# A change to a kernel

A Trainium2 kernel in raw Bass. Each change is traced through the code before it is run; then its result is given, and at the end why.

## The inputs

The reference program's inputs, by name, type and shape:

~~~text
x: float32 [8, 256, 128]
ctx_1024: float32 [8, 256, 128]
L0_attn_w_qkv: float32 [384, 128]
L0_attn_b_qkv: float32 [384]
L0_attn_w_out: float32 [128, 128]
L0_attn_b_out: float32 [128]
L0_xattn_gamma_x: float32 [128]
L0_xattn_beta_x: float32 [128]
L0_xattn_gamma_l: float32 [128]
L0_xattn_beta_l: float32 [128]
L0_xattn_Wq: float32 [128, 512]
L0_xattn_Wkv: float32 [128, 1024]
L0_xattn_Wo: float32 [512, 128]
L0_ffn_router_w: float32 [8, 128]
L0_ffn_W1: float32 [8, 128, 512]
L0_ffn_b1: float32 [8, 512]
L0_ffn_W2: float32 [8, 512, 128]
L0_ffn_b2: float32 [8, 128]
~~~

## The kernel

This version passes the check below. Parts that the changes do not touch are left out, as marked.

~~~python
import math
from contextlib import ExitStack
import numpy as np
import concourse.bass as bass
from concourse import mybir
ALU = mybir.AluOpType
ACT = mybir.ActivationFunctionType
AX = mybir.AxisListType.X
F32 = mybir.dt.float32
F16 = mybir.dt.float16
BF16 = mybir.dt.bfloat16
I32 = mybir.dt.int32
P = 128
NB, S, D = 8, 256, 128
NT = NB * S // P
NH, DH = 16, 8
XH, XD = 8, 64
INNER = XH * XD
KC = 2 * S // P
NE, FF = 8, 512
FC = FF // P
# ... lines 22 to 29 left out
def shape_constants():
    c = np.zeros((P, C_END), np.float32)
    c[:, C_ID:C_ID + P] = np.eye(P)
    half = XD // 2
# ... lines 34 to 45 left out
class Step:
    def __init__(self, t=None, r=None):
        self.t = t
        if r is None:
            self.f, self.a, self.b, self.c = t + 1, t, t - 1, t - 2
            self.F, self.A, self.B, self.C = (0 <= n < NB for n in (t + 1, t, t - 1, t - 2))
        else:
            self.f, self.a, self.b, self.c = r + 3, r + 2, r + 1, r
            self.F = self.A = self.B = self.C = True
            self.t = None
# ... lines 56 to 67 stand in the diff
        u += ["oT", "att"] * self.A + ["pT3", "o2T0", "o2T1", "xo"] * self.B
        return u
    def use(self, name):
        here = self.uses()
        at = here.index(name)
        bank = at % 2
        local = at // 2
        def rises(t):
            n = len(Step(t).uses())
            return (n + 1 - bank) // 2
        if self.t is not None:
            return bank, sum(rises(t) for t in range(-1, self.t)) + local
        before = sum(rises(t) for t in range(-1, 2))
        return bank, self.r * rises(2) + (before + local)
def each_step(engine, body):
    for t in (-1, 0, 1):
        body(Step(t))
    with engine.Fori(0, 5) as r:
        body(Step(r=r))
    for t in (7, 8, 9):
        body(Step(t))
def wait(engine, sem, value):
    if not isinstance(value, int) or value > 0:
        engine.wait_ge(sem, value)
def build(nc, x, ctx_in, wqkv, bqkv, wout, bout, gam, wq, wk, wks, wv, wo, wr, w1, b1, w2, b2, cst, sel, out):
    ctx = ExitStack()
    with ctx:
        def sb(name, shape, dt=F32):
            return ctx.enter_context(nc.sbuf_tensor(name, shape, dt))
        def pb(name, shape, dt=F32):
            return ctx.enter_context(nc.psum_tensor(name, shape, dt))
        def sem(name):
            return ctx.enter_context(nc.semaphore(name))
        xs = sb("xs", [P, NT, D])
        cx = sb("cx", [P, NT, D])
        vall = sb("vall", [P, NT, D])
        y3 = vall
        yT = cx[:, :, :].rearrange("p t d -> p (t d)")
# ... lines 106 to 110 left out
        gam_s = sb("gam_s", [P, 4])
        wq_s = sb("wq_s", [P, INNER])
        wk_s = sb("wk_s", [P, INNER])
        wks_s = sb("wks_s", [P, INNER])
        wv_s = sb("wv_s", [P, INNER])
# ... lines 116 to 132 left out
        mv2 = sb("mv2", [P, 4, 2])
        var4 = sb("var4", [P, 4])
        lv4 = sb("lv4", [P, 4])
        rs4 = sb("rs4", [P, 4])
        xn = sb("xn", [P, 2, D])
        xnT = sb("xnT", [P, S])
        qk = sb("qk", [P, 2, 2 * D])
        ss = sb("ss", [P, 2, 2, NH])
        l2 = sb("l2", [P, 2, 2, NH])
        qn = sb("qn", [P, 2, 2, D])
        sq = qn[:, :, :, :].rearrange("p k c d -> p k (c d)")
# ... lines 144 to 146 left out
        X = sb("X", [P, NH, 2, S])
        L = sb("L", [P, NH, 2, S])
        ncol = sb("ncol", [P, NH, 2])
        rcol = sb("rcol", [P, NH, 2])
        vp = sb("vp", [P, NH, 2, DH + 2])
        aoT = sb("aoT", [P, 4, S])
        den = sb("den", [P, 2, NH])
        rden = sb("rden", [P, 2, NH])
        o = sb("o", [P, 2, D])
        oT = sb("oT", [P, S])
        cn = sb("cn", [P, 2, D])
        cT = sb("cT", [P, S])
# ... lines 159 to 172 stand in the diff
        mT = sb("mT", [XH, S], BF16)
        E = sb("E", [P, 2, KC, S])
        sel_f = E[:, :, :, :].rearrange("p a b c -> p (a b c)")[0:XH, 0:XH * P]
        rpv = sb("rpv", [P, 2, 4])
        oh = sb("oh", [XD + 1, 4, S])
        o2 = sb("o2", [P, 2, INNER])
        o2T = sb("o2T", [P, 4, S])
        yn = sb("yn", [P, 2, D])
        yTs = sb("yTs", [P, S])
        Xf = X[:, :, :, :].rearrange("p a b c -> p (a b c)")
        w1_s = Xf[:, 0:NE * FF].rearrange("p (e f) -> p e f", e=NE)
        w2_s = Xf[:, NE * FF:2 * NE * FF].rearrange("p (e c d) -> p e c d", e=NE, c=FC)
# ... lines 185 to 188 left out
        G = Lf[:, 2 * NT * P:4 * NT * P].bitcast(BF16).rearrange("p (r q) -> p r q", r=4)
        o2f = o2[:, :, :].rearrange("p a b -> p (a b)")
        probs, tmp8, hot = (o2f[:, n * NT * NE:(n + 1) * NT * NE].rearrange("p (t e) -> p t e", t=NT) for n in range(3))
        hotb = o2f[:, 768:768 + NT * NE // 2].bitcast(BF16).rearrange("p (t e) -> p t e", t=NT)
        dest = o2f[:, 832:832 + NT].bitcast(I32)
        r16 = o2f[:, 848:848 + 6 * NT].rearrange("p (n t) -> p n t", n=6)
        eqd = o2f[:, 512:512 + 2 * P].rearrange("p (r q) -> p r q", r=2)
        zero = aoT[:, :, :].rearrange("p g q -> p (g q)")[:, 0:CAP]
# ... lines 197 to 204 stand in the diff
        psW = pb("psW", [P, 2, 512])
        psC = pb("psC", [P, 2, 512])
        psS = pb("psS", [P, KC, S])
        psA = pb("psA", [P, 512])
        psP = pb("psP", [P, 512])
        psAg = psA[:, :].rearrange("p (g q) -> p g q", g=2)
        psPh = psP[:, :].rearrange("p (h q) -> p h q", h=2)
        ring = [psC[:, 0, :], psC[:, 1, :], psS[:, 0:2, :].rearrange("p a b -> p (a b)"),
                psS[:, 2:4, :].rearrange("p a b -> p (a b)")]
        psR = psA[:, 0:NT * NE].rearrange("p (t e) -> p t e", t=NT)
        x_loaded, ctx_loaded, attn_w_loaded = sem("x_loaded"), sem("ctx_loaded"), sem("attn_w_loaded")
        xattn_w_loaded, exp_b_loaded, exp_w_loaded = sem("xattn_w_loaded"), sem("exp_b_loaded"), sem("exp_w_loaded")
        dve_consts = sem("dve_consts")
        x_var_ready, x_rs_ready = sem("x_var_ready"), sem("x_rs_ready")
        work_filled = [sem(f"work_filled{n}") for n in range(2)]
        work_read = [sem(f"work_read{n}") for n in range(2)]
        xn_ready, ss_ready, l2_ready, stack_ready = sem("xn_ready"), sem("ss_ready"), sem("l2_ready"), sem("stack_ready")
        cos_done, clip_done, ln_done, diff_done = sem("cos_done"), sem("clip_done"), sem("ln_done"), sem("diff_done")
        act_chain, kern_done, vp_ready, av_done = sem("act_chain"), sem("kern_done"), sem("vp_ready"), sem("av_done")
        ao_stored, o_ready, oh_stored = sem("ao_stored"), sem("o_ready"), sem("oh_stored")
# ... lines 225 to 231 stand in the diff
        zeroed, scattered = sem("zeroed"), sem("scattered")
        xin_loaded = [sem(f"xin_loaded{n}") for n in range(4)]
        xinT_filled, xinT_ready = sem("xinT_filled"), sem("xinT_ready")
        h_filled, h_stored, y_filled, y_stored = sem("h_filled"), sem("h_stored"), sem("y_filled"), sem("y_stored")
        gathered, final_ready, out_done = sem("gathered"), sem("final_ready"), sem("out_done")
        y_saved = [sem(f"y_saved{n}") for n in range(2)]
        block = ctx.enter_context(nc.Block())
        def W(s, name):
            bank, n = s.use(name)
            return bank, n, psW[:, bank, :]
        blocks = [(0, blk) for blk in range(4)] + [(e, 0) for e in range(1, NE)]
        def store_hidden(eng, m, first):
# ... lines 244 to 247 left out
            for c in range(first, FC, 2):
                eng.wait_ge(h_filled, FC * m + c + 1)
                dst, src, bias = hT[m % 2][:, c, 0:width], ring[c][:, 0:width], b1_s[:, e, c:c + 1]
                if first == 0:
                    eng.activation(dst, src, ACT.Relu, bias=bias).then_inc(h_even, 1)
                else:
                    eng.tensor_scalar(dst, src, bias, 0.0, ALU.add, ALU.max).then_inc(h_odd, 1)
        h_even, h_odd = sem("h_even"), sem("h_odd")
        ybank = [psP[:, :], psW[:, 1, :]]
        @block.sync
        def _(sp):
            sp.dma_start(xs[:, :, :], x.rearrange("(t p) d -> p t d", p=P)).then_inc(x_loaded, 16)
            for dst, src in ((cst_s, cst), (wqkv_s, wqkv), (bqkv_s, bqkv), (wout_s, wout), (bout_s, bout)):
                sp.dma_start(dst[:, :], src).then_inc(attn_w_loaded, 16)
            sp.dma_start(cx[:, :, :], ctx_in.rearrange("(t p) d -> p t d", p=P)).then_inc(ctx_loaded, 16)
            for dst, src in ((gam_s, gam), (wk_s, wk), (wks_s, wks), (wv_s, wv), (wq_s, wq), (sel_f, sel), (wr_s, wr)):
                sp.dma_start(dst if dst is sel_f else dst[:, :], src).then_inc(xattn_w_loaded, 16)
            sp.dma_start(wo_s[:, :, :], wo.rearrange("(c p) d -> p c d", p=P)).then_inc(xattn_w_loaded, 16)
            sp.dma_start(b1_s[:, :, :], b1.rearrange("p (e c) -> p e c", e=NE)).then_inc(exp_b_loaded, 16)
            sp.dma_start(b2_s[:, :], b2).then_inc(exp_b_loaded, 16)
            sp.wait_ge(dve_consts, 1)
# ... lines 269 to 290 stand in the diff
                if e > 4:
                    sp.wait_ge(xinT_filled, e - 4)
                row = (e - 1) * CAP
                sp.dma_start(xin[:, r, 0:2, :], x_slots[row:row + 2 * P, :].rearrange("(c p) d -> p c d", p=P))\
                  .then_inc(xin_loaded[r], 16)
                sp.dma_start(xin[0:CAP - 2 * P, r, 2, :], x_slots[row + 2 * P:row + CAP, :]).then_inc(xin_loaded[r], 16)
            for e in range(1, NE):
                r = e % 2
                sp.wait_ge(y_stored, 4 + e)
# ... lines 300 to 302 left out
                sp.dma_start(y_slots[row + 2 * P:row + CAP, :], yo[0:CAP - 2 * P, r, 2, :]).then_inc(y_saved[r], 16)
            out_v = out.rearrange("(t p) d -> p t d", p=P)
            for n in range(4):
                sp.wait_ge(final_ready, n + 1)
                sp.dma_start(out_v[:, 4 * n:4 * n + 4, :], xs[:, 4 * n:4 * n + 4, :]).then_inc(out_done, 16)
            sp.wait_ge(out_done, 64)
            for r in range(2):
                sp.wait_ge(y_saved[r], 32 * len(range(r or 2, NE, 2)))
            sp.wait_ge(zeroed, 16 * 7)
# ... lines 312 to 323 stand in the diff
            for t in range(NT):
                pool.indirect_dma_start(x_slots, bass.IndirectOffsetOnAxis(ap=dest[:, t:t + 1], axis=0),
                                        y3[:, t, :], None, bounds_check=SLOTS - 1, oob_is_err=False)\
                    .then_inc(scattered, 16)
            for r in range(2):
                pool.wait_ge(y_saved[r], 32 * len(range(r or 2, NE, 2)))
            pool.wait_ge(y_stored, 4)
            for t in range(NT):
                pool.indirect_dma_start(res[:, t, :], None, y_slots,
                                        bass.IndirectOffsetOnAxis(ap=dest[:, t:t + 1], axis=0),
                                        bounds_check=SLOTS - 1, oob_is_err=False).then_inc(gathered, 16)
        @block.scalar
        def _(act):
# ... lines 337 to 341 left out
            def head(s, h):
                act.wait_ge(scores_done, s.b * XH + h + 1)
                wait(act, pv_done, s.b * XH + h - 1)
                act.activation(E[:, h % 2, :, :], psS[:, :, :], ACT.Exp).then_inc(exps_done, 1)
            def store_head(s, h):
                act.wait_ge(pv_done, s.b * XH + h + 1)
                if h >= 4:
                    bank, u, _ = W(s, f"pT{h // 2 - 2}")
                    act.wait_ge(work_filled[bank], u + 1)
                act.activation(oh[:, h % 4, :], psPh[0:XD + 1, h % 2, :], ACT.Copy).then_inc(oh_stored, 1)
            def inv_std(c, var, rs, value):
                act.wait_ge(var, value)
                act.activation(lv4[:, c:c + 2], var4[:, c:c + 2], ACT.Ln)
# ... lines 355 to 367 stand in the diff
                        act.wait_ge(clip_done, s.a * 8 + 2 * g + 2)
                        act.activation(L[:, hs, :, :], X[:, hs, :, :], ACT.Ln, bias=1.0)
                        act.activation(X[:, hs, :, :], X[:, hs, :, :], ACT.Ln, bias=1.0, scale=-1.0)\
# ... lines 371 to 387 stand in the diff
                        act.wait_ge(diff_done, s.a * 4 + g + 1)
                        xg = X[:, 4 * g:4 * g + 4, :, :]
                        act.activation(xg, xg, ACT.Tanh, scale=0.25).then_inc(act_chain, 1)
                    for g in range(4):
                        act.wait_ge(act_chain, s.a * 12 + g + 1)
                        xg = X[:, 4 * g:4 * g + 4, :, :]
# ... lines 394 to 399 left out
                def kernel_value(g):
                    act.wait_ge(act_chain, s.a * 12 + 8 + g + 1)
                    xg = X[:, 4 * g:4 * g + 4, :, :]
                    act.activation(xg, xg, ACT.Exp, scale=DECAY).then_inc(kern_done, 1)
# ... lines 404 to 427 left out
        def norm_pair(dve, dst, src, mean, rs, done):
            for c in range(2):
                last = dve.tensor_scalar(dst(c), src(c), mean(c), rs(c), ALU.subtract, ALU.mult)
            last.then_inc(done, 1)
        @block.vector
        def _(dve):
            dve.memset(zero[:, :], 0.0).then_inc(dve_consts, 1)
# ... lines 435 to 450 left out
            dve.tensor_scalar(lnvar[:, :], mv[:, :, 1], LN_EPS, None, ALU.add).then_inc(x_var_ready, 1)
# ... lines 452 to 455 left out
            dve.tensor_copy(sel_s[:, :], sel_f).then_inc(dve_consts, 1)
            dve.wait_ge(x_rs_ready, 1)
            def flat(ap):
                return ap.rearrange("p a b -> p (a b)")
            def body(s):
                def filled(name):
# ... lines 462 to 467 stand in the diff
                              lambda c: lnrs[:, bass.ds(2 * s.f + c, 1)], xn_ready)
                if s.B:
# ... lines 470 to 475 stand in the diff
                if s.B:
# ... lines 477 to 548 stand in the diff
                if s.F:
                    dve.wait_ge(l2_ready, s.f + 1)
                    for kind in range(2):
                        dve.tensor_tensor(
                            qn[:, kind, :, :].rearrange("p c (h d) -> p c h d", h=NH),
                            qk[:, :, kind * D:kind * D + D].rearrange("p c (h d) -> p c h d", h=NH),
                            l2[:, :, kind, :].rearrange("p c (h a) -> p c h a", a=1).to_broadcast([P, 2, NH, DH]), ALU.mult)
                    dve.drain()
                    def twice(ap):
                        return ap.rearrange("p g (a d) -> p g a d", a=1).to_broadcast([P, 2 * NH, 2, DH])
                    for kind in range(2):
                        unit = qn[:, kind, :, :].rearrange("p c (h d) -> p (c h) d", h=NH)
                        high = stack[:, kind, :, 0:3:2, :] if kind == 0 else stack[:, kind, :, 0:2, :]
                        dve.tensor_copy(high, twice(unit))
                    dve.drain()
                    for kind in range(2):
                        unit = qn[:, kind, :, :].rearrange("p c (h d) -> p (c h) d", h=NH)
                        low = stack[:, kind, :, 1:4:2, :] if kind == 0 else stack[:, kind, :, 2:4, :]
                        last = dve.tensor_tensor(low, twice(unit), twice(stack[:, kind, :, 0, :]), ALU.subtract)
                    last.then_inc(stack_ready, 1)
                if s.B:
                    for n in range(2 * XH):
                        read, w = filled(f"mx{n}")
                        dve.tensor_reduce(out=mx[:, n % 2, n // 2:n // 2 + 1], in_=w, op=ALU.max, axis=AX).then_inc(read, 1)
                    dve.drain()
                    dve.tensor_scalar(negm[:, :, :], mx[:, :, :], -1.0, None, ALU.mult).then_inc(negm_ready, 1)
                if s.F:
                    for name, dst in (("qS", qT), ("kS", kT)):
                        read, w = filled(name)
                        dve.tensor_copy(dst[:, :, :].rearrange("p a b -> p (a b)"), w.bitcast(F16)).then_inc(read, 1)
                if s.B:
                    read, w = filled("mT")
                    dve.tensor_copy(mT[:, :], w[0:XH, :].bitcast(BF16)[:, 0:S]).then_inc(read, 1)
                def norm_heads(n):
                    read, w = filled(f"pT{n}")
                    heads = w[:, 0:4 * (XD + 1)].rearrange("p (h q d) -> p h q d", h=2, q=2)
                    dve.reciprocal(rpv[:, n % 2, :].rearrange("p (h q) -> p h q", h=2), heads[:, :, :, XD])
                    dve.drain()
                    dst = o2[:, :, 2 * n * XD:(2 * n + 2) * XD].rearrange("p q (h d) -> p h q d", h=2)
                    dve.tensor_tensor(dst, heads[:, :, :, 0:XD],
                                      rpv[:, n % 2, :].rearrange("p (h q a) -> p h q a", h=2, a=1).to_broadcast([P, 2, 2, XD]),
                                      ALU.mult).then_inc(read, 1)
                def statistics(c, sources, scale, shift, ready):
                    dve.drain()
                    for n, src in enumerate(sources):
                        dve.bn_stats(st2[:, c + n, :], src)
                    dve.drain()
                    for n in range(2):
# ... lines 597 to 616 stand in the diff
                            dve.wait_ge(cos_done, s.f * 8 + 2 * g + pair + 1)
                            dve.tensor_scalar(X[:, 4 * g + 2 * pair:4 * g + 2 * pair + 2, :, :].rearrange("p a b c -> p (a b c)"),
# ... lines 619 to 629 stand in the diff
                    norm_heads(1)
                if s.A:
                    aos = []
                    for q in range(2):
                        read, w = filled(f"ao{q}")
                        aos.append((read, w.rearrange("p (h d) -> p h d", h=NH)))
                        dve.tensor_scalar(den[:, q, :], aos[q][1][:, :, DH + 1], 1e-12, None, ALU.mult)
                    dve.drain()
                    for q in range(2):
                        dve.tensor_tensor(den[:, q, :], den[:, q, :], aos[q][1][:, :, DH], ALU.max)
# ... lines 640 to 642 left out
                    for q in range(2):
                        dve.tensor_tensor(o[:, q, :].rearrange("p (h d) -> p h d", h=NH), aos[q][1][:, :, 0:DH],
                                          rden[:, q, :].rearrange("p (h a) -> p h a", a=1).to_broadcast([P, NH, DH]),
                                          ALU.mult).then_inc(aos[q][0], 1)
# ... lines 647 to 649 left out
                if s.A:
                    read, w = filled("oT")
                    dve.tensor_copy(oT[:, :], w[:, 0:S]).then_inc(read, 1)
                    read, w = filled("att")
                    xa = xs[:, bass.ds(2 * s.a, 2), :]
                    dve.tensor_tensor(xa, xa,
                                      w[:, 0:S].rearrange("p (c d) -> p c d", c=2), ALU.add).then_inc(read, 1)
                    statistics(0, [flat(xs[:, bass.ds(2 * s.a + c, 1), :]) for c in range(2)],
                               1.0 + LN_EPS, LN_EPS * LN_EPS, x1_var_ready)
                if s.B:
                    norm_heads(3)
                    for n in range(2):
                        read, w = filled(f"o2T{n}")
                        dve.tensor_copy(o2T[:, 2 * n:2 * n + 2, :].rearrange("p a b -> p (a b)"), w).then_inc(read, 1)
                    read, w = filled("xo")
                    xo_t = xs[:, bass.ds(2 * s.b, 2), :]
                    dve.tensor_tensor(xo_t, xo_t, w[:, 0:S].rearrange("p (c d) -> p c d", c=2), ALU.add).then_inc(read, 1)
# ... lines 667 to 734 left out
            def store_inputs(m):
                e = blocks[m][0]
                dve.wait_ge(xinT_filled, e)
                if e > 2:
                    dve.wait_ge(h_filled, FC * (m - 1))
# ... lines 740 to 761 left out
            for n in range(4):
                dve.wait_ge(gathered, 16 * NT) if n == 0 else None
                dve.tensor_tensor(xs[:, 4 * n:4 * n + 4, :], xs[:, 4 * n:4 * n + 4, :],
                                  res[:, 4 * n:4 * n + 4, :], ALU.add).then_inc(final_ready, 1)
        @block.tensor
        def _(pe):
            pe.wait_ge(attn_w_loaded, 80)
            pe.wait_ge(dve_consts, 2)
            def body(s):
                def fill(name):
                    bank, u, w = W(s, name)
                    wait(pe, work_read[bank], u)
                    return work_filled[bank], w
                def stored(name):
                    bank, u, _ = W(s, name)
                    pe.wait_ge(work_read[bank], u + 1)
                def turn(name, src, ready, value):
                    pe.wait_ge(ready, value)
                    full, w = fill(name)
# ... lines 781 to 790 stand in the diff
                        if c == 0:
                            stored("xnT")
# ... lines 793 to 798 stand in the diff
                            stored("ctxT")
# ... lines 800 to 826 stand in the diff
                        mm = pe.matmul(w[:, c * NE:(c + 1) * NE], yTs[:, c * P:(c + 1) * P], wr_s[:, :],
# ... lines 828 to 838 stand in the diff
                        full, w = fill(name)
                        wv_ = w.bitcast(F16).rearrange("p (g c t) -> p g c t", g=4, c=2)
                        for g in range(4):
                            for c in range(2):
                                src = stack[:, kind, c * NH + 4 * g:c * NH + 4 * g + 4, :, :].rearrange("p h s d -> p (h s d)")
                                mm = pe.transpose(wv_[:, g, c, :], src, id16[:, :])
                        mm.then_inc(full, 1)
                if s.B:
                    pe.wait_ge(negm_ready, s.b + 1)
                    full, w = fill("mT")
                    for c in range(2):
                        mm = pe.transpose(w[0:XH, :].bitcast(BF16)[:, c * P:(c + 1) * P], negm[:, c, :], idb[:, :])
                    mm.then_inc(full, 1)
                def scores(h):
# ... lines 853 to 863 stand in the diff
                    pe.wait_ge(exps_done, s.b * XH + h + 1)
                    wait(pe, oh_stored, s.b * XH + h)
                    for c in range(KC):
                        mm = pe.matmul(psPh[0:XD + 1, h % 2, :], V[:, c, h, :], E[:, h % 2, c, :],
                                       start=(c == 0), stop=(c == KC - 1))
                    mm.then_inc(pv_done, 1)
                def attention(g):
                    pe.wait_ge(vp_ready, s.a * 4 + g + 1)
                    wait(pe, ao_stored, s.a * 4 + g - 1)
                    for c in range(2):
                        for j in range(4):
                            h = 4 * g + j
                            mm = pe.matmul(psAg[32 * j:32 * j + DH + 2, g % 2, :], vp[:, h, c, :], X[:, h, c, :],
                                           start=(c == 0), stop=(c == 1), tile_position=(0, 32 * j))
                    mm.then_inc(av_done, 1)
                def cosines(g, pair):
                    if g == 0 and pair == 0:
                        stored("kS")
                    wait(pe, clip_done, s.f * 8 + 2 * g + pair)
                    for c in range(2):
                        for m in range(2):
                            j = 2 * pair + m
                            rows = slice(32 * j, 32 * j + 32)
                            mm = pe.matmul(psC[:, m, c * S:(c + 1) * S], kT[rows, g, c * P:(c + 1) * P], qT[rows, g, :],
# ... lines 888 to 894 stand in the diff
                    full, w = fill(f"pT{n}")
                    for m in range(2):
                        for q in range(2):
                            at = (2 * m + q) * (XD + 1)
                            mm = pe.transpose(w[:, at:at + XD + 1], oh[:, (2 * n + m) % 4, q * P:(q + 1) * P],
                                              ident[0:XD + 1, 0:XD + 1])
                    mm.then_inc(full, 1)
                for g in range(4):
                    if s.A:
# ... lines 904 to 916 left out
                if s.A:
                    pe.wait_ge(ao_stored, s.a * 4 + 4)
                    for q in range(2):
                        full, w = fill(f"ao{q}")
                        for g in range(4):
                            mm = pe.transpose(w[:, g * P:(g + 1) * P], aoT[:, g, q * P:(q + 1) * P], ident)
                        mm.then_inc(full, 1)
# ... lines 924 to 1075 left out
~~~

## The check

Each version is built for the chip and then run in the instruction-level simulator with its race detector on. The run must end, and the outputs must be finite and agree with the reference within bounds. A version can fail by a data race, a semaphore race, a deadlock, NaN or inf, wrong values, a read of memory that it has not written, or a refusal by the build. The simulator fills memory that was never written with NaN and refuses most reads of bytes that still belong to an earlier tile.

## Change 1, to the kernel above

~~~diff
--- before.py
+++ after.py
@@ -56,12 +56,9 @@
             self.r = r
     def uses(self):
         u = []
-        u += ["xnT"] * self.F + ["ctxT"] * self.B
-        u += [f"qkv{c}" for c in range(2)] * self.F
-        u += [f"kx{n}" for n in range(4)] * self.B + [f"v{n}" for n in range(2)] * self.B
-        u += ["yT"] * self.C + ["latT"] * self.B
-        u += ["v2", "v3", "q0", "q1", "kl0", "kl1"] * self.B
-        u += ["logits"] * self.C
+        u += ["latT"] * self.B + ["xnT"] * self.F + ["ctxT", "q0", "q1"] * self.B
+        u += ["qkv0", "qkv1"] * self.F + ["kl0", "kl1", "kx0", "kx1", "kx2", "kx3"] * self.B
+        u += ["yT", "logits"] * self.C
         u += [f"mx{n}" for n in range(2 * XH)] * self.B
         u += ["qS", "kS"] * self.F + ["mT"] * self.B
         u += ["pT0", "pT1"] * self.B + ["ao0", "ao1"] * self.A + ["pT2"] * self.B
@@ -159,14 +156,10 @@
         ln = sb("ln", [P, 2, D])
         lT = sb("lT", [P, S])
         kcs = sb("kcs", [P, 4, 2, S])
-        k1 = sb("k1", [P, 4, 2 * S], F16)
-        k2 = sb("k2", [P, 4, 2 * S], F16)
-        q1 = sb("q1", [P, 4, S], F16)
-        q2 = sb("q2", [P, 4, S], F16)
-        KS = sb("KS", [P, XH, 2 * S], F16)
-        QQ = sb("QQ", [P, 2, XH, S], F16)
-        Q1 = QQ[:, 0]
-        Q2 = QQ[:, 1]
+        kf = sb("kf", [P, 4, 2 * S])
+        qf = sb("qf", [P, 4, S])
+        kb = sb("kb", [P, 4, 2 * S], BF16)
+        qb = sb("qb", [P, 4, S], BF16)
         V = sb("V", [P, KC, XH, XD + 1])
         mx = sb("mx", [P, 2, XH])
         negm = sb("negm", [P, 2, XH], BF16)
@@ -197,8 +190,7 @@
         zb = sb("zb", [P, P], BF16)
         xin = E[:, :, :, :].rearrange("p a b c -> p (a b c)")[:, 0:4 * 3 * D].rearrange("p (r c d) -> p r c d", r=4, c=3)
         xinT = kcs[:, :, :, :].rearrange("p a b c -> p (a b c)")[:, 0:2 * CAP].rearrange("p (r s) -> p r s", r=2)
-        hT = [KS[:, :, :].rearrange("p a b -> p (a b)").bitcast(F32).rearrange("p (c s) -> p c s", c=FC),
-              QQ[:, :, :, :].rearrange("p k a b -> p (k a b)").bitcast(F32).rearrange("p (c s) -> p c s", c=FC)]
+        hT = [kf, sb("hT1", [P, FC, 2 * S])]
         yo = o2T[:, :, :].rearrange("p a b -> p (a b)")[:, 0:2 * 3 * D].rearrange("p (r c d) -> p r c d", r=2, c=3)
         x_slots = nc.dram_tensor("x_slots", (SLOTS, D), F32, kind="Internal").ap()
         y_slots = nc.dram_tensor("y_slots", (SLOTS, D), F32, kind="Internal").ap()
@@ -225,7 +217,8 @@
         x1_var_ready, x1_rs_ready = sem("x1_var_ready"), sem("x1_rs_ready")
         x2_var_ready, x2_rs_ready = sem("x2_var_ready"), sem("x2_rs_ready")
         cn_ready, ln_ready, yn_ready = sem("cn_ready"), sem("ln_ready"), sem("yn_ready")
-        split_ready, stacked = sem("split_ready"), sem("stacked")
+        qf_ready, kl_ready, kx_ready, kqb_ready = sem("qf_ready"), sem("kl_ready"), sem("kx_ready"), sem("kqb_ready")
+        v_filled, v_stored = sem("v_filled"), sem("v_stored")
         negm_ready, scores_done, exps_done, pv_done = sem("negm_ready"), sem("scores_done"), sem("exps_done"), sem("pv_done")
         lg_sub, lg_exp, pbc_ready, prow_filled, prow_ready = sem("lg_sub"), sem("lg_exp"), sem("pbc_ready"), sem("prow_filled"), sem("prow_ready")
         g_ready, g_used, rank_done, dest_ready = sem("g_ready"), sem("g_used"), sem("rank_done"), sem("dest_ready")
@@ -269,22 +262,9 @@
             for n in range(NE - 1):
                 rows = x_slots[n * CAP:(n + 1) * CAP, :].rearrange("a d -> (a d)").rearrange("(p f) -> p f", p=P)
                 sp.dma_start(rows, zero[:, :]).then_inc(zeroed, 16)
-            def body(s):
-                if s.t == 8:
-                    sp.wait_ge(av_done, 4 * NB)
-                    sp.dma_start(w1_s, w1.rearrange("e p f -> p e f")).then_inc(exp_w_loaded, 16)
-                    sp.dma_start(w2_s, w2.rearrange("e (c p) d -> p e c d", p=P)).then_inc(exp_w_loaded, 16)
-                if not s.B:
-                    return
-                sp.wait_ge(split_ready, s.b + 1)
-                wait(sp, scores_done, s.b * XH)
-                for dst, low, high in ((KS[:, :, :], k1, k2), (Q1, q1, q1), (Q2, q2, q2)):
-                    heads = dst.rearrange("p (c two) n -> p two c n", two=2)
-                    for two in range(2):
-                        for half, src in ((0, low), (1, high)):
-                            sp.dma_start(heads[64 * half:64 * half + 64, two], src[64 * two:64 * two + 64, :, :])\
-                              .then_inc(stacked, 16)
-            each_step(sp, body)
+            sp.wait_ge(av_done, 4 * NB)
+            sp.dma_start(w1_s, w1.rearrange("e p f -> p e f")).then_inc(exp_w_loaded, 16)
+            sp.dma_start(w2_s, w2.rearrange("e (c p) d -> p e c d", p=P)).then_inc(exp_w_loaded, 16)
             sp.wait_ge(scattered, 16 * NT)
             for e in range(1, NE):
                 r = (e - 1) % 4
@@ -312,12 +292,23 @@
         @block.gpsimd
         def _(pool):
             def body(s):
-                if not s.A:
-                    return
+                def round_heads(dst, src, ready):
+                    pool.wait_ge(dve_consts, 1)
+                    pool.wait_ge(ready, s.b + 1)
+                    pool.tensor_scalar(dst, src, 1.0, None, ALU.mult).then_inc(kqb_ready, 1)
                 for g in range(4):
-                    pool.wait_ge(ln_done, s.a * 4 + g + 1)
-                    pool.tensor_tensor(X[:, 4 * g:4 * g + 4, :, :], X[:, 4 * g:4 * g + 4, :, :],
-                                       L[:, 4 * g:4 * g + 4, :, :], ALU.subtract).then_inc(diff_done, 1)
+                    if s.A:
+                        pool.wait_ge(ln_done, s.a * 4 + g + 1)
+                        pool.tensor_tensor(X[:, 4 * g:4 * g + 4, :, :], X[:, 4 * g:4 * g + 4, :, :],
+                                           L[:, 4 * g:4 * g + 4, :, :], ALU.subtract).then_inc(diff_done, 1)
+                    if s.B and g == 0:
+                        round_heads(qb[:, :, :], qf[:, :, :], qf_ready)
+                        round_heads(kb[:, :, S:2 * S], kf[:, :, S:2 * S], kl_ready)
+                    if s.B and g == 1:
+                        pool.wait_ge(kx_ready, s.b + 1)
+                        pool.tensor_tensor(kf[:, :, 0:S], kcs[:, :, 0, :], kcs[:, :, 1, :], ALU.add)
+                        pool.drain()
+                        pool.tensor_scalar(kb[:, :, 0:S], kf[:, :, 0:S], 1.0, None, ALU.mult).then_inc(kqb_ready, 1)
             each_step(pool, body)
             pool.wait_ge(dest_ready, 1)
             pool.wait_ge(zeroed, 16 * 7)
@@ -355,13 +346,13 @@
                 act.drain()
                 act.activation(rs4[:, c:c + 2], lv4[:, c:c + 2], ACT.Exp, scale=-0.5).then_inc(rs, 1)
             def body(s):
-                def value_tile(n):
-                    bank, u, w = W(s, f"v{n}")
+                def value_tiles(n):
                     if n == 0:
                         wait(act, pv_done, s.b * XH)
-                    act.wait_ge(work_filled[bank], u + 1)
-                    act.activation(V[:, n, :, 0:XD], w.rearrange("p (h d) -> p h d", h=XH), ACT.Copy)\
-                       .then_inc(work_read[bank], 1)
+                    act.wait_ge(v_filled, 2 * s.b + n + 1)
+                    act.activation(V[:, 2 - 2 * n:4 - 2 * n, :, 0:XD],
+                                   psS[:, :, :].rearrange("p (t c) (h d) -> p t (c h) d", t=2, d=XD), ACT.Copy)\
+                       .then_inc(v_stored, 1)
                 for g in range(4):
                     if s.A:
                         hs = slice(4 * g, 4 * g + 4)
@@ -371,17 +362,13 @@
                            .then_inc(ln_done, 1)
                     if g == 0 and s.C:
                         inv_std(2, x2_var_ready, x2_rs_ready, s.c + 1)
-                    if g == 1 and s.B:
-                        value_tile(0)
-                        value_tile(1)
+                    if g < 2 and s.B:
+                        value_tiles(g)
                     if g == 1 and s.F:
                         act.wait_ge(ss_ready, s.f + 1)
                         act.activation(l2[:, :, :, :], ss[:, :, :, :], ACT.Ln)
                         act.drain()
                         act.activation(l2[:, :, :, :], l2[:, :, :, :], ACT.Exp, scale=-0.5).then_inc(l2_ready, 1)
-                    if g == 2 and s.B:
-                        value_tile(2)
-                        value_tile(3)
                 if s.A:
                     act.preload_act_table_set(TA_TABLE)
                     for g in range(4):
@@ -462,6 +449,10 @@
                     bank, u, w = W(s, name)
                     dve.wait_ge(work_filled[bank], u + 1)
                     return work_read[bank], w
+                if s.B:
+                    dve.wait_ge(x1_rs_ready, s.b + 1)
+                    norm_pair(dve, lambda c: ln[:, c, :], lambda c: flat(xs[:, bass.ds(2 * s.b + c, 1), :]),
+                              lambda c: mv2[:, c, 0:1], lambda c: rs4[:, c:c + 1], ln_ready)
                 if s.F:
                     norm_pair(dve, lambda c: xn[:, c, :], lambda c: flat(xs[:, bass.ds(2 * s.f + c, 1), :]),
                               lambda c: flat(mv[:, bass.ds(2 * s.f + c, 1), 0:1]),
@@ -470,6 +461,9 @@
                     norm_pair(dve, lambda c: cn[:, c, :], lambda c: flat(cx[:, bass.ds(2 * s.b + c, 1), :]),
                               lambda c: flat(mv[:, bass.ds(NT + 2 * s.b + c, 1), 0:1]),
                               lambda c: lnrs[:, bass.ds(NT + 2 * s.b + c, 1)], cn_ready)
+                    read, w = filled("latT")
+                    dve.tensor_scalar(lT[:, :], w[:, 0:S], gam_s[:, 2:3], gam_s[:, 3:4], ALU.mult, ALU.add)\
+                       .then_inc(read, 1)
                 if s.F:
                     read, w = filled("xnT")
                     dve.tensor_copy(xnT[:, :], w[:, 0:S]).then_inc(read, 1)
@@ -477,72 +471,45 @@
                     read, w = filled("ctxT")
                     dve.tensor_scalar(cT[:, :], w[:, 0:S], gam_s[:, 0:1], gam_s[:, 1:2], ALU.mult, ALU.add)\
                        .then_inc(read, 1)
+                    for n in range(2):
+                        read, w = filled(f"q{n}")
+                        dve.tensor_scalar(qf[:, 2 * n:2 * n + 2, :].rearrange("p a b -> p (a b)"), w,
+                                          XD ** -0.5, None, ALU.mult).then_inc(read, 1)
+                    dve.drain().then_inc(qf_ready, 1)
                 if s.F:
                     for c in range(2):
                         read, w = filled(f"qkv{c}")
                         dve.tensor_tensor(qk[:, c, :], w[:, 0:2 * D], bqkv_s[:, 0:2 * D], ALU.add)
                         dve.tensor_tensor(flat(vall[:, bass.ds(2 * s.f + c, 1), :]), w[:, 2 * D:3 * D],
                                           bqkv_s[:, 2 * D:3 * D], ALU.add).then_inc(read, 1)
-                    dve.drain()
-                    dve.tensor_tensor(sq[:, :, :], qk[:, :, :], qk[:, :, :], ALU.mult)
-                    dve.drain()
-                    dve.tensor_reduce(out=ss[:, :, :, :].rearrange("p c k h -> p (c k h)"),
-                                      in_=sq[:, :, :].rearrange("p c (g d) -> p (c g) d", d=DH), op=ALU.add, axis=AX)
-                    dve.drain()
-                    dve.tensor_scalar(ss[:, :, :, :], ss[:, :, :, :], 1e-24, None, ALU.max).then_inc(ss_ready, 1)
-                if s.B:
+                if s.B:
+                    for n in range(2):
+                        read, w = filled(f"kl{n}")
+                        dve.tensor_copy(kf[:, 2 * n:2 * n + 2, S:2 * S], w.rearrange("p (a b) -> p a b", a=2))\
+                           .then_inc(read, 1)
+                    dve.drain().then_inc(kl_ready, 1)
                     for n in range(4):
                         read, w = filled(f"kx{n}")
                         dve.tensor_tensor(kcs[:, n, :, :].rearrange("p a b -> p (a b)"), w, rope, ALU.mult)\
                            .then_inc(read, 1)
+                    dve.drain().then_inc(kx_ready, 1)
+                if s.F:
+                    dve.drain()
+                    dve.tensor_tensor(sq, qk[:, :, :], qk[:, :, :], ALU.mult)
+                    dve.drain()
+                    dve.tensor_reduce(out=ss[:, :, :, :].rearrange("p c k h -> p (c k h)"),
+                                      in_=sq.rearrange("p c (g d) -> p (c g) d", d=DH), op=ALU.add, axis=AX)
+                    dve.drain()
+                    dve.tensor_scalar(ss[:, :, :, :], ss[:, :, :, :], 1e-24, None, ALU.max).then_inc(ss_ready, 1)
                 if s.C:
                     dve.wait_ge(x2_rs_ready, s.c + 1)
-                    for c in range(2):
-                        dve.tensor_scalar(yn[:, c, :], flat(xs[:, bass.ds(2 * s.c + c, 1), :]), mv2[:, 2 + c, 0:1],
-                                          rs4[:, 2 + c:3 + c], ALU.subtract, ALU.mult)
-                    last = dve.tensor_scalar(flat(y3[:, bass.ds(2 * s.c, 1), :]), flat(xs[:, bass.ds(2 * s.c, 1), :]),
-                                             mv2[:, 2, 0:1], rs4[:, 2:3], ALU.subtract, ALU.mult)
-                    last.then_inc(yn_ready, 1)
-                    dve.tensor_scalar(flat(y3[:, bass.ds(2 * s.c + 1, 1), :]), flat(xs[:, bass.ds(2 * s.c + 1, 1), :]),
-                                      mv2[:, 3, 0:1], rs4[:, 3:4], ALU.subtract, ALU.mult)
-                if s.B:
-                    dve.wait_ge(x1_rs_ready, s.b + 1)
-                    norm_pair(dve, lambda c: ln[:, c, :], lambda c: flat(xs[:, bass.ds(2 * s.b + c, 1), :]),
-                              lambda c: mv2[:, c, 0:1], lambda c: rs4[:, c:c + 1], ln_ready)
-                if s.B:
-                    dve.drain()
-                    dve.tensor_tensor(kcs[:, :, 0, :], kcs[:, :, 0, :], kcs[:, :, 1, :], ALU.add)
-                    wait(dve, stacked, s.b * 192)
-                if s.C:
+                    norm_pair(dve, lambda c: yn[:, c, :], lambda c: flat(xs[:, bass.ds(2 * s.c + c, 1), :]),
+                              lambda c: mv2[:, 2 + c, 0:1], lambda c: rs4[:, 2 + c:3 + c], yn_ready)
+                    dve.drain()
+                    dve.tensor_copy(y3[:, bass.ds(2 * s.c, 2), :], yn[:, :, :])
                     read, w = filled("yT")
-                    dve.tensor_copy(yT[:, bass.ds(s.c * S, S)], w[:, 0:S])
-                    dve.tensor_copy(yTs[:, :], w[:, 0:S]).then_inc(read, 1)
-                if s.B:
-                    read, w = filled("latT")
-                    dve.tensor_scalar(lT[:, :], w[:, 0:S], gam_s[:, 2:3], gam_s[:, 3:4], ALU.mult, ALU.add)\
-                       .then_inc(read, 1)
-                    dve.drain()
-                    dve.tensor_copy(k1[:, :, 0:S], kcs[:, :, 0, :])
-                    dve.drain()
-                    dve.tensor_tensor(k2[:, :, 0:S], kcs[:, :, 0, :], k1[:, :, 0:S], ALU.subtract)
-                    qs = [filled(f"q{n}") for n in range(2)]
-                    for n, (read, w) in enumerate(qs):
-                        dve.tensor_scalar(q1[:, 2 * n:2 * n + 2, :].rearrange("p a b -> p (a b)"), w,
-                                          XD ** -0.5, None, ALU.mult)
-                    dve.drain()
-                    for n, (read, w) in enumerate(qs):
-                        dve.scalar_tensor_tensor(q2[:, 2 * n:2 * n + 2, :].rearrange("p a b -> p (a b)"), w,
-                                                 XD ** -0.5, q1[:, 2 * n:2 * n + 2, :].rearrange("p a b -> p (a b)"),
-                                                 ALU.mult, ALU.subtract).then_inc(read, 1)
-                    ks = [filled(f"kl{n}") for n in range(2)]
-                    for n, (read, w) in enumerate(ks):
-                        dve.tensor_copy(k1[:, 2 * n:2 * n + 2, S:2 * S], w.rearrange("p (a b) -> p a b", a=2))
-                    dve.drain()
-                    for n, (read, w) in enumerate(ks):
-                        dve.tensor_tensor(k2[:, 2 * n:2 * n + 2, S:2 * S], w.rearrange("p (a b) -> p a b", a=2),
-                                          k1[:, 2 * n:2 * n + 2, S:2 * S], ALU.subtract).then_inc(read, 1)
-                    dve.drain().then_inc(split_ready, 1)
-                if s.C:
+                    dve.tensor_copy(yTs[:, :], w[:, 0:S])
+                    dve.tensor_copy(yT[:, bass.ds(s.c * S, S)], w[:, 0:S]).then_inc(read, 1)
                     read, w = filled("logits")
                     dve.tensor_copy(lgs[:, bass.ds(2 * s.c, 2), :], w[:, 0:2 * NE].rearrange("p (c e) -> p c e", c=2))\
                        .then_inc(read, 1)
@@ -597,20 +564,29 @@
                         dve.bn_aggr(mv2[:, c + n, :], st2[:, c + n, :])
                     dve.drain()
                     dve.tensor_scalar(var4[:, c:c + 2], mv2[:, c:c + 2, 1], scale, shift, ALU.mult, ALU.add).then_inc(ready, 1)
+                def values_over_sums(g):
+                    hs = slice(4 * g, 4 * g + 4)
+                    dve.wait_ge(kern_done, s.a * 4 + g + 1)
+                    dve.tensor_reduce(out=ncol[:, hs, :], in_=X[:, hs, :, :], op=ALU.add, axis=AX)
+                    dve.drain()
+                    dve.reciprocal(rcol[:, hs, :], ncol[:, hs, :])
+                    dve.drain()
+                    for c in range(2):
+                        dve.tensor_tensor(vp[:, hs, c, 0:DH],
+                                          vall[:, bass.ds(2 * s.a + c, 1), 32 * g:32 * g + 32]
+                                          .rearrange("p a (h d) -> p (a h) d", h=4),
+                                          rcol[:, hs, c:c + 1].to_broadcast([P, 4, DH]), ALU.mult)
+                    dve.tensor_copy(vp[:, hs, :, DH], rcol[:, hs, :]).then_inc(vp_ready, 1)
+                if s.A:
+                    values_over_sums(0)
                 for g in range(4):
-                    hs = slice(4 * g, 4 * g + 4)
                     if s.A:
-                        dve.wait_ge(kern_done, s.a * 4 + g + 1)
-                        dve.tensor_reduce(out=ncol[:, hs, :], in_=X[:, hs, :, :], op=ALU.add, axis=AX)
-                        dve.drain()
-                        dve.reciprocal(rcol[:, hs, :], ncol[:, hs, :])
-                        dve.drain()
-                        for c in range(2):
-                            dve.tensor_tensor(vp[:, hs, c, 0:DH],
-                                              vall[:, bass.ds(2 * s.a + c, 1), 32 * g:32 * g + 32]
-                                              .rearrange("p a (h d) -> p (a h) d", h=4),
-                                              rcol[:, hs, c:c + 1].to_broadcast([P, 4, DH]), ALU.mult)
-                        dve.tensor_copy(vp[:, hs, :, DH], rcol[:, hs, :]).then_inc(vp_ready, 1)
+                        if g < 3:
+                            values_over_sums(g + 1)
+                        if s.t == 0 and g == 0:
+                            dve.wait_ge(zeroed, 16 * 7)
+                        dve.wait_ge(av_done, s.a * 4 + g + 1)
+                        dve.tensor_copy(aoT[:, g, :], psAg[:, g % 2, :]).then_inc(ao_stored, 1)
                     if s.F:
                         wait(dve, av_done, s.f * 4 + g - 3)
                         for pair in range(2):
@@ -619,11 +595,6 @@
                                               psC[:, :, :].rearrange("p a b -> p (a b)"),
                                               float(np.float32(-1.0 + CLIP)), float(np.float32(1.0 - CLIP)),
                                               ALU.max, ALU.min).then_inc(clip_done, 1)
-                    if s.A:
-                        if s.t == 0 and g == 0:
-                            dve.wait_ge(zeroed, 16 * 7)
-                        dve.wait_ge(av_done, s.a * 4 + g + 1)
-                        dve.tensor_copy(aoT[:, g, :], psAg[:, g % 2, :]).then_inc(ao_stored, 1)
                     if s.B and g == 2:
                         norm_heads(0)
                 if s.B:
@@ -781,10 +752,32 @@
                     for c in range(2):
                         mm = pe.transpose(w[:, c * P:(c + 1) * P], src[:, c, :], ident)
                     mm.then_inc(full, 1)
+                def values(n, src):
+                    if n == 0:
+                        wait(pe, exps_done, s.b * XH)
+                    else:
+                        pe.wait_ge(v_stored, 2 * s.b + 1)
+                    for c in range(2):
+                        mm = pe.matmul(psS[:, 2 * c:2 * c + 2, :].rearrange("p a b -> p (a b)"),
+                                       src[:, c * P:(c + 1) * P], wv_s[:, :], start=True, stop=True)
+                    mm.then_inc(v_filled, 1)
+                if s.B:
+                    turn("latT", ln, ln_ready, s.b + 1)
                 if s.F:
                     turn("xnT", xn, xn_ready, s.f + 1)
                 if s.B:
                     turn("ctxT", cn, cn_ready, s.b + 1)
+                def keys_or_queries(name, weights):
+                    for n in range(2):
+                        full, w = fill(f"{name}{n}")
+                        for m in range(2):
+                            c = 2 * n + m
+                            mm = pe.matmul(w[:, m * S:(m + 1) * S], weights[:, c * P:(c + 1) * P], lT[:, :],
+                                           start=True, stop=True)
+                        mm.then_inc(full, 1)
+                if s.B:
+                    stored("latT")
+                    keys_or_queries("q", wq_s)
                 if s.F:
                     for c in range(2):
                         full, w = fill(f"qkv{c}")
@@ -793,6 +786,8 @@
                         pe.matmul(w[:, 0:3 * D], xnT[:, c * P:(c + 1) * P], wqkv_s[:, :], start=True, stop=True)\
                           .then_inc(full, 1)
                 if s.B:
+                    keys_or_queries("kl", wk_s)
+                    values(0, lT)
                     for n in range(4):
                         full, w = fill(f"kx{n}")
                         if n == 0:
@@ -800,27 +795,8 @@
                         pe.matmul(w[:, 0:S], wk_s[:, n * P:(n + 1) * P], cT[:, :], start=True, stop=True)
                         pe.matmul(w[:, S:2 * S], wks_s[:, n * P:(n + 1) * P], cT[:, :], start=True, stop=True)\
                           .then_inc(full, 1)
-                    for n in range(2):
-                        full, w = fill(f"v{n}")
-                        pe.matmul(w, cT[:, n * P:(n + 1) * P], wv_s[:, :], start=True, stop=True).then_inc(full, 1)
                 if s.C:
                     turn("yT", yn, yn_ready, s.c + 1)
-                if s.B:
-                    turn("latT", ln, ln_ready, s.b + 1)
-                    for n in range(2):
-                        full, w = fill(f"v{2 + n}")
-                        if n == 0:
-                            stored("latT")
-                        pe.matmul(w, lT[:, n * P:(n + 1) * P], wv_s[:, :], start=True, stop=True).then_inc(full, 1)
-                    for name, weights in (("q", wq_s), ("kl", wk_s)):
-                        for n in range(2):
-                            full, w = fill(f"{name}{n}")
-                            for m in range(2):
-                                c = 2 * n + m
-                                mm = pe.matmul(w[:, m * S:(m + 1) * S], weights[:, c * P:(c + 1) * P], lT[:, :],
-                                               start=True, stop=True)
-                            mm.then_inc(full, 1)
-                if s.C:
                     full, w = fill("logits")
                     stored("yT")
                     for c in range(2):
@@ -828,11 +804,15 @@
                                        start=True, stop=True)
                     mm.then_inc(full, 1)
                 if s.B:
-                    pe.wait_ge(stacked, (s.b + 1) * 192)
+                    values(1, cT)
+                if s.B:
+                    pe.wait_ge(kqb_ready, 3 * s.b + 3)
                     for n in range(2 * XH):
                         h, c = n // 2, n % 2
+                        rows = slice(XD * (h % 2), XD * (h % 2) + XD)
                         full, w = fill(f"mx{n}")
-                        pe.matmul(w, Q1[:, h, c * P:(c + 1) * P], KS[:, h, :], start=True, stop=True).then_inc(full, 1)
+                        pe.matmul(w, qb[rows, h // 2, c * P:(c + 1) * P], kb[rows, h // 2, :], start=True, stop=True)\
+                          .then_inc(full, 1)
                 if s.F:
                     pe.wait_ge(stack_ready, s.f + 1)
                     for kind, name in enumerate(("qS", "kS")):
@@ -853,11 +833,10 @@
                     wait(pe, exps_done, s.b * XH + h)
                     if h == 0:
                         stored("mT")
+                    rows = slice(XD * (h % 2), XD * (h % 2) + XD)
                     for c in range(KC):
                         dst = psS[:, c, :]
-                        keys = KS[:, h, c * P:(c + 1) * P]
-                        pe.matmul(dst, keys, Q1[:, h, :], start=True, stop=False)
-                        pe.matmul(dst, keys, Q2[:, h, :], start=False, stop=False)
+                        pe.matmul(dst, kf[rows, h // 2, c * P:(c + 1) * P], qf[rows, h // 2, :], start=True, stop=False)
                         mm = pe.matmul(dst, sel_s[:, h * P:(h + 1) * P], mT[:, :], start=False, stop=True)
                     mm.then_inc(scores_done, 1)
                 def weighted(h):
@@ -888,7 +867,7 @@
                                            start=True, stop=True)
                     mm.then_inc(cos_done, 1)
                 if s.B:
-                    stored("v3")
+                    pe.wait_ge(v_stored, 2 * s.b + 2)
                     scores(0)
                 def turn_heads(n):
                     pe.wait_ge(oh_stored, s.b * XH + 2 * n + 2)
~~~

### Trace

1. Hunks in order.
- `uses()`: new order, four `v` uses dropped. Touches psW banks and the `work_filled`/`work_read` counts.
- SBUF: k1, k2, q1, q2, KS, QQ out; kf, qf (F32), kb, qb (BF16) in.
- `hT`: now `[kf, sb("hT1", ...)]`.
- Semaphores: split_ready and stacked out; qf_ready, kl_ready, kx_ready, kqb_ready, v_filled, v_stored in.
- SP: stacking DMAs gone; w1/w2 loads follow `av_done >= 32`.
- Pool: rounds qf and kf to BF16 and adds the kcs halves.
- ACT: `value_tiles(0/1)` from psS.
- DVE: ln first, latT and q early, kx and yn moved, `values_over_sums` one group ahead, aoT copy before clip.
- PE: `values`, `keys_or_queries`, mx from qb/kb, scores from kf/qf on 64 rows, wait on v_stored.

2. psW order for a full step. `uses()` gives latT, xnT, ctxT, q0, q1, qkv0, qkv1, kl0, kl1, kx0..3, yT, logits, mx0..15. PE fills latT, xnT, ctxT, q, qkv, kl, (values 0 in psS), kx, yT, logits, (values 1), mx. DVE reads latT, xnT, ctxT, q, qkv, kl, kx, yT, logits, mx. All three agree. latT is bank 0 local 0, xnT bank 1 local 0, ctxT bank 0 local 1. At t=-1 only xnT, qkv0, qkv1, qS, kS exist, and the same filtering occurs in each engine. In the loop `self.r * rises(2)` uses the new list. Counts close.

3. Space and aliases. Out: 4096+4096+2048+2048+8192+8192 = 28672 bytes. In: kf 8192, qf 4096, kb 4096, qb 2048, hT1 8192 = 26624 bytes. The total shrinks. `hT[0]`=kf is [P,4,512], and FC is 4. The last PE reads of kf come before scores_done, and the exps, PV and pT3 chain puts them before DVE finishes its last B step.

4. SP. w1_s and w2_s cover 2*4096 = 8192 floats, all of X. The wait for 32 means the last attention has read X. Nothing later on SP is needed by the steps, so blocking there is harmless. The waits on split_ready and stacked left with their blocks in the printed lines.

5. lT and cT. latT's read increments after lT is written, and `stored("latT")` precedes q0. kl and `values(0, lT)` follow on the same queue. Does the next lT write overtake `values(0)`? DVE has waited for kx, filled after it, and the Trainium skill's TensorE page states that matmuls complete in program order. cT is last read by `values(1, cT)`, before mx0, which DVE waits for. Closed. ln is rewritten only after latT of the previous step was filled.

6. x1_rs_ready at the top of DVE. At t=1, b=0 needs count 1, from statistics of a=0 at t=0. The loop over g on ACT does not hold `inv_std(0, ...)`; that call lies in lines left out. The printed lines put the variance at the end of the previous DVE step, which needs nothing from the next. No printed cycle.

7. psS and V. For b=0: `values(0)` waits exps_done >= 0, writes columns 0:512 and 512:1024, one bank each, then v_filled=1. ACT waits v_filled 1, copies to `V[:, 2:4]`, v_stored=1. `values(1)` waits v_stored 1; ACT waits v_filled 2, writes `V[:, 0:2]`, v_stored=2; scores(0) waits 2. Mid-loop b=4: 9, 9, 10, 10, with exps_done >= 32. Latent keys sit at S:2S, that is key tiles 2 and 3, which matches lT going to V[2:4]. In the view, column 512t+(4c+h)*64+d is head 4c+h. V's earlier readers are covered by `wait(act, pv_done, s.b * XH)`.

8. Can ACT's early value waits lock? ACT g=0 needs PE `values(0)`, which needs latT, xnT, ctxT, q and qkv handled by DVE; none of those reads needs ACT of this step. ACT g=1 needs `values(1)`, after logits. DVE reaches logits after x2_rs_ready, supplied by ACT at g=0 before `value_tiles(0)`. DVE's l2_ready wait is after logits. Pool's ln_done at g=1 comes from ACT before `value_tiles(1)`. No cycle.

9. Pool. Its operands are all SBUF, as the GPSIMD page requires. For b=0: qf_ready 1, qb, kqb=1; kl_ready 1, kb high half, kqb=2; kx_ready 1, kf low half, drain, kb low half, kqb=3. PE waits 3; for b=7 it waits 24. All increments come from one engine and PE needs every one. kf low is written before the drain, so its completion precedes the third increment.

10. Write-after-read of the new buffers. qf and kf are read by scores(0..7); DVE's wait for pT3 in that step follows PV 7, exps 7 and scores 7. kcs is read by Pool before kqb 3b+3, then PE mx, then DVE mx. kb and qb are read by mx; Pool's next write waits on qf_ready, raised after DVE consumed every mx. Closed.

11. DVE group loop. Order for A: values 0, values 1, aoT 0, clip 0, values 2, aoT 1, and so on. The clip needs av_done a*4+g+1, already waited for. vp of group g+1 was last read in the previous a, whose av_done DVE saw. aoT's first write still waits for zeroed at t=0. Could kern_done a*4+g+2 before clip g lock? It would if ACT ran kernel_value(g+1) only behind heads whose scores PE issues after cosines(g,1). Those call sites on ACT and PE are left out, so this is an open risk, not a finding.

12. yn. norm_pair raises yn_ready, a drain precedes the copy to y3, and y3 tile 2c is behind the vall rows still needed (a=c+2). The yT slice covers cx tiles 2c and 2c+1, while cn reads 2b=2c+2. Closed. `sq` is already a three-dimensional access pattern.

13. Matmul operands. mx uses 64 rows of BF16 at partition 0 or 64 with N=512, legal. Successive mx uses of one bank alternate row tiles every two, but `fill` waits for the read first. Max values from BF16 operands only shift the exponent, since mT is applied to all keys alike, so accuracy rests on fp32 kf/qf.

14. scores(h) for odd h. `kf[64:128]` with start=True is followed by `sel_s` with mT on 8 rows at partition 0, into the same psS bank, with no wait. The PSUM page warns that different row tiles must not write one bank at the same time, measured for tiles of one tiling mode. Here one tile is 64 rows and the other belongs to an 8-row operand, so the modes differ, and the Trainium skill does not say what happens between modes. For even h the rows overlap. In order of completion the accumulation is right: start, then add. This remains a hardware risk, not shown to be a checked fault.

15. Weighing. Every new handoff counted closes. The riskiest accesses are the odd-head pair in scores, and psS shared by values and scores, the latter closed by `pe.wait_ge(v_stored, 2 * s.b + 2)`. The residual doubts are the row-tile pair of step 14 and the unseen interleaving of step 11. The forecast is a pass, with a PSUM conflict or a deadlock as the alternatives.

Verdict before the run: it passes the check (chance of passing: 69 in 100).

### Result

The version failed with a data race.

~~~text
PsumBankConflict: PSUM bank conflict (core 0): PE WRITE(psA) and the earlier DVE READ(psA) both use PSUM bank 6, partitions 0-31, and nothing orders them: the earlier instruction is DVE instruction #916 and engine PE is only synchronized with DVE instructions through #915.
Prior Instruction I-1984 : DVE TensorCopy wait:S[av_done]>=29 out=[dt.float32@aoT_set:[[1024, 128], [1, 256]]] in=[dt.float32@psA_set:[[512, 128], [1, 256]]]  update:S[ao_stored]++1
Current Instruction I-3667 :  PE Matmult wait:S[ao_stored]>=28 out=[dt.float32@psA_set+256:[[512, 10], [1, 256]]] in=[dt.float32@X_set+2048:[[8192, 128], [1, 256]], dt.float32@vp_set+80:[[320, 128], [1, 10]]] start_tensor_calc=True stop_tensor_calc=False tile_size=(128, 32) tile_position=(0, 0) 
~~~

## Trying a fix

The message names two halves of bank 6. DVE's copy, `av_done>=29`, reads half 0 for a=7, g=0; its increment makes `ao_stored` 29. PE's matmul writes half 1 for g=1 after `ao_stored>=28`, since `attention` asks for `s.a * 4 + g - 1`. That protects only the half used two groups earlier. Before the change, DVE raised `vp_ready` for g+1 after `aoT` g was copied, which hid the short count. Now `values_over_sums(g + 1)` precedes that copy. At a=7, `s.F` is false, so no clip handoff can supply the order. The repair has to order every copy before the next group's write. PE's own wait does so while keeping the look-ahead. The waits printed for `psPh`, `psC`, `psS` and `psW` already cover whole banks.

~~~diff
--- before.py
+++ after.py
@@ -849,5 +849,5 @@
                 def attention(g):
                     pe.wait_ge(vp_ready, s.a * 4 + g + 1)
-                    wait(pe, ao_stored, s.a * 4 + g - 1)
+                    wait(pe, ao_stored, s.a * 4 + g)
                     for c in range(2):
                         for j in range(4):
~~~

For a=7, g=1 PE now waits for 29, the named copy. No new cycle arises: that copy needs `av_done` 29 and the values of group 1, and PE already waited for the latter through `vp_ready`. At g=0 the count 4a was reached in the previous step. No buffer or increment changes. The remaining risks are the row tiles in `scores` and a later fault that the stop hid, such as one in the left-out expert part. Chance of passing: 82 in 100.

The patched version passed the check.

The pass confirms that waiting for the previous group's `aoT` copy removes the reported conflict; the patched version was not run on a chip. The patch cures the fault and keeps the `values_over_sums` look-ahead. It gives up only the overlap of one group's matmuls with the previous group's copy, which the shared bank did not allow. Raising `vp_ready` after the copy would also order them, at the cost of part of the change.

## Why change 1 failed

The PSUM page of the Trainium skill decides the case: a TensorE write and a VectorE read are to be ordered by bank and 32-partition quadrant, and disjoint columns do not help. Before the change, program order on DVE put the copy ahead of the `vp_ready` increment. The page measured such overlaps as error 1004 with mostly wrong reads, so a chip would be harmed if the two overlap.

The trace in hindsight. Step 11 went wrong. It wrote down "values 0, values 1, aoT 0", the order that breaks the kernel, then checked `vp`, the clip's wait on `av_done`, `zeroed` and `kern_done`, but never the source `psAg[:, g % 2, :]` or the wait in `attention`. Step 15's "Every new handoff counted closes" gives no cover, because this older handoff on `ao_stored` was never counted.

Step 13 miscounts: one bank gets mx0, mx2, mx4, which are heads 0, 1, 2, so the row tile alternates at every use, not every two.

The deadlock doubt of step 11 did not appear in the run of the patched version. The row-tile pair of step 14 still stands in it; the simulator's pass settles nothing about that pair on the chip. The byte totals of step 3 recount correctly.

To carry over. When a change moves a producer ahead of a PSUM read on the same engine, check which waits on that producer's semaphore had also covered the read, and treat column halves of one bank as one resource between engines wherever both accesses touch the same 32-partition quadrant.
